# A change to a kernel

A Trainium2 kernel in raw Bass. Each change is traced through the code before it is run; then its result is given, and at the end why.

## The inputs

From the reference program:

~~~python
kernel_name = 'mk_adaln_d2_jaxref_r8_e98f23'
~~~

The reference program's inputs, by name, type and shape:

~~~text
L0_attn_x: float32 [8, 256, 128]
L0_attn_w_q: float32 [128, 1024]
L0_attn_w_kv: float32 [128, 1024]
L0_attn_w_proj: float32 [64, 1]
L0_attn_ln_local_g: float32 [64]
L0_attn_ln_local_b: float32 [64]
L0_attn_ln_global_g: float32 [64]
L0_attn_ln_global_b: float32 [64]
L0_attn_w_out: float32 [1024, 128]
L0_attn_b_out: float32 [128]
L0_ffn_gate_w: float32 [4, 128, 2730]
L0_ffn_gate_b: float32 [4, 2730]
L0_ffn_up_w: float32 [4, 128, 2730]
L0_ffn_up_b: float32 [4, 2730]
L0_ffn_down_w: float32 [4, 2730, 128]
L0_ffn_down_b: float32 [4, 128]
L0_ffn_router_w: float32 [128, 4]
L0_c: float32 [8, 128]
L0_wmod: float32 [128, 768]
L1_attn_Wq: float32 [128, 128]
L1_attn_bq: float32 [128]
L1_attn_Wk: float32 [128, 128]
L1_attn_bk: float32 [128]
L1_attn_Wv: float32 [128, 128]
L1_attn_bv: float32 [128]
L1_attn_Wo: float32 [128, 128]
L1_attn_bo: float32 [128]
L1_attn_rel_bias: float32 [32, 16]
L1_attn_W1: float32 [128, 128]
L1_attn_b1: float32 [128]
L1_attn_W2: float32 [128, 128]
L1_attn_b2: float32 [128]
L1_ffn_Wg: float32 [128, 16]
L1_ffn_w1: float32 [16, 128, 512]
L1_ffn_w2: float32 [16, 512, 128]
L1_c: float32 [8, 128]
L1_wmod: float32 [128, 768]
~~~

## The kernel

This version passes the check below. Parts that the changes do not touch are left out, as marked.

~~~python
from contextlib import ExitStack
import concourse.bass as bass
from concourse import mybir
import numpy as np
F32 = mybir.dt.float32
F32R = mybir.dt.float32r
BF16 = mybir.dt.bfloat16
U32 = mybir.dt.uint32
I32 = mybir.dt.int32
ALU = mybir.AluOpType
ACT = mybir.ActivationFunctionType
X = mybir.AxisListType.X
P = 128
NB, NT, D = 8, 256, 128
TILES = NT // P
TOK = NB * NT
H0, DH0 = 16, 64
HP = H0 // 2
INNER = H0 * DH0
# ... lines 20 to 37 left out
for _name, _width in (("ident", P), ("ones", P), ("before", P), ("mask", 2 * SCOLS), ("cosk", TILES * DH0),
                      ("sink", TILES * DH0), ("rotq", 2 * NT), ("segs", TILES * 32), ("iota", SEG),
# ... lines 40 to 43 left out
def constants():
# ... lines 45 to 57 left out
    freq = (1.0 / np.float32(10000.0) ** (np.arange(0, DH0, 2, dtype=np.float32) / np.float32(DH0))).astype(np.float32)
    angle = (np.arange(NT, dtype=np.float32)[:, None] * freq[None, :]).astype(np.float32)
    angle = np.concatenate([angle, angle], 1)
    sign = np.where(np.arange(DH0) < DH0 // 2, -1.0, 1.0)
    cos, sin = np.cos(angle.astype(np.float64)), np.sin(angle.astype(np.float64)) * sign
    put("cosk", cos.reshape(TILES, P, DH0).transpose(1, 0, 2))
    put("sink", sin.reshape(TILES, P, DH0).transpose(1, 0, 2))
    scale = float(DH0) ** -0.5
# ... lines 66 to 76 left out
class Bank:
# ... lines 78 to 80 left out
    def index(self, name, slot):
        early = [x for x, kind in self.order if kind == "E"]
        late = [x for x, kind in self.order if kind == "L"]
        every = [x for x, _ in self.order]
        ne, nl = len(early), len(late)
        if isinstance(slot, int) and slot <= 0:
            return (slot + 1) * ne + early.index(name)
# ... lines 88 to 96 left out
    def wait_emptied(self, eng, name, slot):
        if not (isinstance(slot, int) and slot < -1):
            eng.wait_ge(self.drained, self.index(name, slot) + 1)
# ... lines 100 to 106 left out
    for slot in range(6, NB + 1):
# ... lines 108 to 116 left out
def known_zero(n):
    return isinstance(n, int) and n <= 0
def layer0_attention(nc, io, keep):
    with ExitStack() as ctx:
# ... lines 121 to 131 left out
        half = sb("half", [P, TILES * H0])
# ... lines 133 to 135 left out
        wproj = sb("wproj", [P, DH0])
        lng = sb("lng", [P, 4, DH0])
# ... lines 138 to 149 left out
        rs = sb("rs", [P, TILES])
# ... lines 151 to 153 left out
        kvr = sb("kvr", [P, TILES, INNER])
        kvs = sb("kvs", [P, TILES, INNER])
        kvc = sb("kvc", [P, TILES, INNER])
        V = sb("V", [P, 2, TILES, INNER])
        wmod = V[:].rearrange("p a t c -> p (a t c)")[:, 0:12 * D].rearrange("p (l n) -> p l n", l=2)
        modr = kvc[0:NB].rearrange("p t c -> p (t c)")[:, 0:12 * D].rearrange("p (l n) -> p l n", l=2)
        mean = sb("mean", [P, TILES, H0])
        ssq = sb("ssq", [P, TILES, H0])
        krs = sb("krs", [P, TILES, H0])
        lg = sb("lg", [P, TILES, H0])
        seg = sb("seg", [H0, 4, NT])
        segm = sb("segm", [H0, 3, NSEG])
        pk = sb("pk", [P, TILES, H0])
        wk = sb("wk", [P, TILES, INNER])
        gc = sb("gc", [P, 4, DH0])
        gsq = sb("gsq", [P, 4, DH0])
        gst = sb("gst", [P, 3, 4])
        gk = sb("gk", [P, 4, DH0])
# ... lines 172 to 217 left out
        ln_step = sem("ln_step")
        ln_rstd = sem("ln_rstd")
        kv_rot = sem("kv_rot")
        kv_a = sem("kv_a"); kv_r = sem("kv_r"); kv_mean = sem("kv_mean"); kv_c = sem("kv_c")
        kv_sq = sem("kv_sq"); kv_ss = sem("kv_ss"); kv_norm = sem("kv_norm")
        lg_mul = sem("lg_mul"); lg_red = sem("lg_red"); seg_step = sem("seg_step"); seg_exp = sem("seg_exp")
        wk_done = sem("wk_done")
# ... lines 225 to 235 left out
        bank1 = Bank(sem("a1_full"), sem("a1_drained"), "hT:E kv01:E kv11:E pkT:E router:L kT0:E kT1:E kT3:E")
        where = {}
        for b, t in ((bank0, A0), (bank1, A1)):
# ... lines 239 to 243 left out
        def _(sp):
# ... lines 245 to 254 left out
            sp.dma_start(lng[:], io["ln"].partition_broadcast(P)).then_inc(w_in, 16)
# ... lines 256 to 260 left out
            w_halves = io["w_q"].rearrange("p (h s d) -> p h s d", s=2, d=DH0 // 2)
            q_halves = wq[:, 1].rearrange("p (h s d) -> p h s d", s=2, d=DH0 // 2)
# ... lines 263 to 270 left out
            for e in range(E0):
                sp.dma_start(io["list0"][e * TOK:(e + 1) * TOK].rearrange("(p a r) d -> p a (r d)", p=P, r=2), zero[:, None, :].broadcast_to([P, TOK // P // 2, 256])).then_inc(filled, 16)
            sp.dma_start(io["list1"][0:TOK].rearrange("(p a r) d -> p a (r d)", p=P, r=2), zero[:, None, :].broadcast_to([P, TOK // P // 2, 256])).then_inc(filled, 16)
            sp.wait_ge(gv_zero, 1)
            def pooled_values(b, bp):
# ... lines 276 to 279 left out
                for g in range(4):
                    for e in range(2):
                        sp.dma_start(gv[16 * e:16 * e + 16, bp, 2 * g:2 * g + 2, e * DH0:(e + 1) * DH0],
# ... lines 283 to 292 left out
        def _(pe):
# ... lines 294 to 310 left out
            def hT_mm(slot, b):
                pe.wait_ge(ln_step, 6 * (b + 1))
# ... lines 313 to 316 left out
            def kv_mm(slot, b, bp, t, n):
                if t == 0 and n == 0:
                    bank1.wait_emptied(pe, "hT", slot)
# ... lines 320 to 322 left out
            def lgT_mm(slot, b):
                pe.wait_ge(lg_red, 2 * (b + 1))
                bank, a = use("lgT", slot)
                for k in range(TILES):
                    mm = pe.transpose(a[0:H0, k * P:(k + 1) * P], lg[:, k, :], ident)
                mm.then_inc(bank.full, 1)
            def pkT_mm(slot, b):
                pe.wait_ge(seg_step, SEG_STEPS * (b + 1))
                bank, a = use("pkT", slot)
                take_waits(pe, taken)
                for k in range(TILES):
                    mm = pe.transpose(a[:, k * H0:(k + 1) * H0], seg[:, 2, k * P:(k + 1) * P], ident[0:H0, 0:H0])
                mm.then_inc(bank.full, 1)
            def G_mm(slot, b):
                pe.wait_ge(wk_done, 2 * (b + 1))
                bank, a = use("G", slot)
                for g in range(4):
                    for k in range(TILES):
                        mm = pe.matmul(a[32 * g:32 * g + 32, 0:256], cst("segs")[:, 32 * k:32 * k + 32],
                                       wk[:, k, 256 * g:256 * g + 256], start=(k == 0), stop=(k == TILES - 1))
# ... lines 343 to 349 left out
            def kT_mm(slot, b, bp, c):
                if c == 0:
                    pe.wait_ge(kv_norm, 6 * (b + 1))
                bank, a = use(f"kT{c}", slot)
                for u in range(2):
                    for k in range(TILES):
                        mm = pe.transpose(a[:, u * NT + k * P:u * NT + (k + 1) * P],
                                          V[:, bp, k, (2 * c + u) * P:(2 * c + u + 1) * P], ident)
# ... lines 358 to 365 left out
            def scores(n, b, bp, hp):
                if hp == 0:
                    bank1.wait_emptied(pe, "kT3", b - 1)
# ... lines 369 to 395 left out
            def av(n, b, bp, hp):
# ... lines 397 to 403 left out
                for t in range(TILES):
                    pe.matmul(O[:, t * P:(t + 1) * P], pT[0:32, pb, t, 3 * P:4 * P], gv[:, bp, hp, :],
                              start=True, stop=False, skip_group_check=True)
                    for e in range(2):
                        for kt, i in enumerate(blocks[t]):
                            mm = pe.matmul(O[:, t * P + e * DH0:t * P + (e + 1) * DH0], pT[:, pb, e, i * P:(i + 1) * P],
                                           V[:, bp, kt, (2 * hp + e) * DH0:(2 * hp + e + 1) * DH0],
# ... lines 411 to 444 left out
            def slot_program(slot, bp):
                heads, early, late, _ = parts(slot)
                np_ = 1 - bp
                for hp in range(HP):
                    n = slot * HP + hp
                    if hp == 0 and early:
# ... lines 451 to 460 left out
                    if last:
                        av(n - 1, slot if hp > 0 else slot - 1, bp if hp > 0 else np_, (hp - 1) % HP)
                    if early and hp == 0:
                        for k in range(2):
                            kv_mm(slot, slot + 1, np_, 0, k)
                    if late and hp == 1:
                        out_mm(slot, slot - 1)
                    if early and hp == 1:
                        for k in range(2):
                            kv_mm(slot, slot + 1, np_, 1, k)
                    if early and hp == 4:
                        lgT_mm(slot, slot + 1)
                    if early and hp == 5:
# ... lines 474 to 480 left out
                    if early and hp == 6:
                        kT_mm(slot, slot + 1, np_, 0)
                        G_mm(slot, slot + 1)
                    if early and hp == 7:
                        for c in range(1, 4):
                            kT_mm(slot, slot + 1, np_, c)
# ... lines 487 to 492 left out
                        q_proj(n + 1, np_, 0)
# ... lines 494 to 498 left out
        def _(act):
# ... lines 500 to 510 left out
            def slot_program(slot, bp):
                heads, early, late, _ = parts(slot)
                np_ = 1 - bp
                b, l = slot + 1, slot - 1
                for hp in range(HP):
                    n = slot * HP + hp
                    if early and hp == 0:
                        bank1.wait_full(act, "hT", slot)
                        if not known_zero(b - 1):
                            act.wait_ge(q_mm, HP * (b - 1))
                        act.copy(hT[:, np_, :], A1[:, 0:NT]).then_inc(bank1.drained, 1)
# ... lines 522 to 541 left out
                    if early and hp in (0, 1):
                        t = hp
                        for k, (bank, a) in enumerate(((bank0, A0), (bank1, A1))):
# ... lines 545 to 548 left out
                    if early and hp in (2, 3):
# ... lines 550 to 552 left out
                    if early and hp == 4:
# ... lines 554 to 564 left out
                    if early and hp == 6:
                        bank0.wait_emptied(act, "G", slot)
                        act.activation(gsq[:], gc[:], ACT.Square).then_inc(g_sq, 1)
                    if early and hp in (6, 7):
                        for c in ((0,) if hp == 6 else (1, 2, 3)):
# ... lines 570 to 573 left out
                            act.copy(kT[:, np_, 2 * c:2 * c + 2, NSEG:KEYS[1]],
# ... lines 575 to 577 left out
        def _(dve):
# ... lines 579 to 584 left out
            dve.memset(half[:], -0.5).then_inc(half_set, 1)
# ... lines 586 to 610 left out
            def mods(b, m):
                return modb[:, bass.ds(b, 1), m * D:(m + 1) * D].broadcast_to([P, TILES, D])
            def layernorm1(b):
                if not known_zero(b):
                    dve.wait_ge(ln_step, 6 * b)
                take_waits(dve, taken)
                xr = rows(xt, b)
                for t in range(TILES):
                    i = dve.bn_stats(bn[:, t, :], xr[:, t, :])
                i.then_inc(ln_step, 1)
                dve.wait_ge(ln_step, 6 * b + 1)
                take_waits(dve, taken)
                for t in range(TILES):
                    i = dve.bn_aggr(mv[:, t, :], bn[:, t, :])
                i.then_inc(ln_step, 1)
                dve.wait_ge(ln_step, 6 * b + 2)
                dve.tensor_scalar(rs[:], mv[:, :, 1], EPS, None, ALU.add).then_inc(ln_step, 1)
            def layernorm1_end(b):
                dve.wait_ge(ln_rstd, b + 1)
                if not known_zero(b):
                    bank1.wait_emptied(dve, "hT", b - 2)
                xr = rows(xt, b)
                for t in range(TILES):
                    i = dve.tensor_scalar(h[:, t, :], xr[:, t, :], mv[:, t, 0:1], rs[:, t:t + 1], ALU.subtract, ALU.mult)
                i.then_inc(ln_step, 1)
                dve.wait_ge(ln_step, 6 * b + 4)
                dve.tensor_tensor(h[:], h[:], mods(b, MCA), ALU.mult).then_inc(ln_step, 1)
                dve.wait_ge(ln_step, 6 * b + 5)
                dve.tensor_tensor(h[:], h[:], mods(b, MSA), ALU.add).then_inc(ln_step, 1)
            def heads_of(a):
                return a.rearrange("p (h d) -> p h d", d=DH0)
            def kv_rotate(slot, b, t):
                bank0.wait_emptied(dve, f"kv{t}0", slot)
                bank1.wait_emptied(dve, f"kv{t}1", slot)
                if not known_zero(b):
                    dve.wait_ge(wk_done, 2 * b)
                dve.tensor_tensor(heads_of(kvr[:, t, :]), heads_of(kvraw[:, t, :]),
                                  cst("cosk")[:, None, t * DH0:(t + 1) * DH0].broadcast_to([P, H0, DH0]),
                                  ALU.mult).then_inc(kv_a, 1)
                dve.wait_ge(kv_a, 2 * b + t + 1)
                dve.wait_ge(kv_rot, 4 * b + 2 * t + 2)
                dve.tensor_tensor(kvr[:, t, :], kvr[:, t, :], kvs[:, t, :], ALU.add).then_inc(kv_r, 1)
                dve.wait_ge(kv_r, 2 * b + t + 1)
                dve.tensor_reduce(mean[:, t, :], heads_of(kvr[:, t, :]), X, ALU.add).then_inc(kv_mean, 1)
            def kv_center(b, t):
                dve.wait_ge(kv_mean, 2 * b + t + 1)
                if not known_zero(b):
                    dve.wait_ge(kv_norm, 6 * b)
                dve.scalar_tensor_tensor(out=heads_of(kvc[:, t, :]), in0=mean[:, t, :, None].broadcast_to([P, H0, DH0]),
                                         scalar=-1.0 / DH0, in1=heads_of(kvr[:, t, :]), op0=ALU.mult,
                                         op1=ALU.add).then_inc(kv_c, 1)
            def kv_variance(b):
                if not known_zero(b):
                    dve.wait_ge(kv_ss, 3 * b)
                for t in range(TILES):
                    dve.wait_ge(kv_sq, 2 * b + t + 1)
                    dve.tensor_reduce(ssq[:, t, :], heads_of(kvs[:, t, :]), X, ALU.add).then_inc(kv_ss, 1)
                dve.wait_ge(kv_ss, 3 * b + 2)
                dve.tensor_scalar(krs[:], ssq[:], 1.0 / DH0, EPS, ALU.mult, ALU.add).then_inc(kv_ss, 1)
            def logits(b):
                for t in range(TILES):
                    dve.wait_ge(lg_mul, 2 * b + t + 1)
                    dve.tensor_reduce(lg[:, t, :], heads_of(wk[:, t, :]), X, ALU.add).then_inc(lg_red, 1)
            def segment_softmax(slot, b):
                bank0.wait_full(dve, "lgT", slot)
                bank1.wait_emptied(dve, "pkT", slot - 1)
                by_seg = lambda a: a.rearrange("h (g s) -> h g s", s=SEG)
                dve.tensor_reduce(segm[:, 0, :], by_seg(A0[0:H0, 0:NT]), X, ALU.max).then_inc(seg_step, 1)
                dve.wait_ge(seg_step, SEG_STEPS * b + 1)
                dve.tensor_tensor(by_seg(seg[:, 0, :]), by_seg(A0[0:H0, 0:NT]),
                                  segm[:, 0, :, None].broadcast_to([H0, NSEG, SEG]),
                                  ALU.subtract).then_inc(bank0.drained, 1)
            def segment_weights(b):
                by_seg = lambda a: a.rearrange("h (g s) -> h g s", s=SEG)
                dve.wait_ge(seg_exp, b + 1)
                dve.tensor_reduce(segm[:, 1, :], by_seg(seg[:, 1, :]), X, ALU.add).then_inc(seg_step, 1)
                dve.wait_ge(seg_step, SEG_STEPS * b + 2)
                dve.reciprocal(segm[:, 2, :], segm[:, 1, :]).then_inc(seg_step, 1)
                dve.wait_ge(seg_step, SEG_STEPS * b + 3)
                dve.tensor_tensor(by_seg(seg[:, 2, :]), by_seg(seg[:, 1, :]),
                                  segm[:, 2, :, None].broadcast_to([H0, NSEG, SEG]), ALU.mult).then_inc(seg_step, 1)
            def weights_back(slot, b):
                bank1.wait_full(dve, "pkT", slot)
                if not known_zero(b):
# ... lines 695 to 700 stand in the diff
                    dve.wait_ge(g_norm, 3 * b)
                G4 = heads_of(A0[:, 0:256])
                dve.tensor_reduce(gst[:, 0, :], G4, X, ALU.add).then_inc(g_step, 1)
                dve.wait_ge(g_step, G_STEPS * b + 1)
                dve.scalar_tensor_tensor(out=gc[:], in0=gst[:, 0, :, None].broadcast_to([P, 4, DH0]), scalar=-1.0 / DH0,
                                         in1=G4, op0=ALU.mult, op1=ALU.add).then_inc(bank0.drained, 1)
                dve.wait_ge(g_sq, b + 1)
                dve.tensor_reduce(gst[:, 1, :], gsq[:], X, ALU.add).then_inc(g_step, 1)
                dve.wait_ge(g_step, G_STEPS * b + 2)
                dve.tensor_scalar(gst[:, 2, :], gst[:, 1, :], 1.0 / DH0, EPS, ALU.mult, ALU.add).then_inc(g_step, 1)
            def pooled_keys(slot, b, bp):
                bank0.wait_full(dve, "gkT", slot)
                if not known_zero(b - 1):
                    dve.wait_ge(s_mm, 2 * HP * (b - 1))
                for u in range(2):
                    i = dve.tensor_copy(kT[:, bp].rearrange("p (g u) k -> p g u k", u=2)[:, :, u, 0:NSEG],
                                        A0[:, u * P:(u + 1) * P].rearrange("p (g s) -> p g s", g=4)[:, :, 0:NSEG])
                i.then_inc(bank0.drained, 1)
            def residual(slot, b):
                bank0.wait_full(dve, "out", slot)
                if not known_zero(b):
                    dve.wait_ge(r_step, R_STEPS * b)
                dve.tensor_tensor(res[:], A0[:, 0:NT].rearrange("p (t d) -> p t d", t=TILES),
                                  bout[:, None, :].broadcast_to([P, TILES, D]), ALU.add).then_inc(bank0.drained, 1)
                bank0.wait_emptied(dve, "out", slot)
                dve.tensor_tensor(res[:], res[:], mods(b, MGA), ALU.mult).then_inc(r_step, 1)
                dve.wait_ge(r_step, R_STEPS * b + 1)
                dve.tensor_tensor(rows(x1, b), rows(xt, b), res[:], ALU.add).then_inc(r_step, 1)
                dve.wait_ge(r_step, R_STEPS * b + 2)
                take_waits(dve, taken)
                for t in range(TILES):
                    i = dve.bn_stats(bn2[:, t, :], rows(x1, b)[:, t, :])
                i.then_inc(r_step, 1)
                dve.wait_ge(r_step, R_STEPS * b + 3)
                take_waits(dve, taken)
                for t in range(TILES):
                    i = dve.bn_aggr(mv2[:, t, :], bn2[:, t, :])
                i.then_inc(r_step, 1)
                dve.wait_ge(r_step, R_STEPS * b + 4)
                dve.tensor_scalar(rs2[:], mv2[:, :, 1], EPS, None, ALU.add).then_inc(r_step, 1)
            def mlp_rows(slot, b):
                dve.wait_ge(ln2_rstd, b + 1)
                if not known_zero(b):
                    dve.wait_ge(scat, 64 * b)
                    bank0.wait_emptied(dve, "h2T", slot - 1)
                for t in range(TILES):
                    i = dve.tensor_scalar(h2[:, t, :], rows(x1, b)[:, t, :], mv2[:, t, 0:1], rs2[:, t:t + 1],
                                          ALU.subtract, ALU.mult)
                i.then_inc(r_step, 1)
                dve.wait_ge(r_step, R_STEPS * b + 6)
                dve.tensor_tensor(h2[:], h2[:], mods(b, MCB), ALU.mult).then_inc(r_step, 1)
                dve.wait_ge(r_step, R_STEPS * b + 7)
                dve.tensor_tensor(h2[:], h2[:], mods(b, MSB), ALU.add).then_inc(h2_done, 1)
            def choose(slot, b):
                T = T_STEPS * b
                bank1.wait_full(dve, "router", slot)
                if known_zero(b):
                    dve.wait_ge(rl_set, 1)
                    dve.wait_ge(seen_zero, 1)
                else:
                    dve.wait_ge(t_step, T)
                dve.tensor_copy(rl[:, :, 0:E0], A1[:, 0:TILES * E0].rearrange("p (t e) -> p t e", t=TILES))\
                    .then_inc(bank1.drained, 1)
                bank1.wait_emptied(dve, "router", slot)
                dve.wait_ge(rl_set, 1)
                take_waits(dve, taken)
                for t in range(TILES):
                    i = dve.max(top[:, t, :], rl[:, t, :])
                i.then_inc(t_step, 1)
                dve.wait_ge(t_step, T + 1)
                dve.wait_ge(rl_set, 1)
                take_waits(dve, taken)
                for t in range(TILES):
                    i = dve.max_index(topi[:, t, :], top[:, t, :], rl[:, t, :])
                i.then_inc(t_step, 1)
                dve.wait_ge(t_step, T + 2)
                dve.tensor_copy(topf[:], topi[:, :, 0:2]).then_inc(t_step, 1)
                dve.tensor_tensor(ew[:, 0, :], top[:, :, 1], top[:, :, 0], ALU.subtract).then_inc(t_step, 1)
                dve.wait_ge(t_step, T + 3)
                for k in range(2):
                    i = dve.tensor_tensor(hot[:, k], cst("iota")[:, None, 0:E0].broadcast_to([P, TILES, E0]),
                                          topf[:, :, k:k + 1].broadcast_to([P, TILES, E0]), ALU.is_equal)
                i.then_inc(t_step, 1)
                dve.wait_ge(t_step, T + 5)
                dve.tensor_tensor(both[:], hot[:, 0], hot[:, 1], ALU.add).then_inc(t_step, 1)
                dve.tensor_copy(seen[:, 0, :], seen[:, TILES, :]).then_inc(t_step, 1)
                dve.wait_ge(t_step, T + 7)
                dve.tensor_tensor(seen[:, 1, :], seen[:, TILES, :], both[:, 0, :], ALU.add).then_inc(t_step, 1)
                dve.wait_ge(t_step, T + 8)
                dve.tensor_tensor(seen[:, 2, :], seen[:, 1, :], both[:, 1, :], ALU.add).then_inc(t_step, 1)
            def list_places(slot, b):
                T = T_STEPS * b
                bank0.wait_full(dve, "pos", slot)
                dve.scalar_tensor_tensor(out=pos[:], in0=cst("iota")[:, None, 0:E0].broadcast_to([P, TILES, E0]),
                                         scalar=float(TOK), in1=A0[:, 0:TILES * E0].rearrange("p (t e) -> p t e", t=TILES),
                                         op0=ALU.mult, op1=ALU.add).then_inc(bank0.drained, 1)
                bank0.wait_emptied(dve, "pos", slot)
                for k in range(2):
                    i = dve.tensor_tensor(hp_[:, k], hot[:, k], pos[:], ALU.mult)
                i.then_inc(t_step, 1)
                dve.wait_ge(t_step, T + 10)
                dve.tensor_reduce(slotf[:], hp_[:], X, ALU.add).then_inc(t_step, 1)
                dve.wait_ge(t_exp, b + 1)
                dve.tensor_scalar(ew[:, 2, :], ew[:, 1, :], 1.0, None, ALU.add).then_inc(t_step, 1)
                dve.wait_ge(t_step, T + 12)
                dve.reciprocal(mixw[:, bass.ds(b * TILES, TILES), 0:1], ew[:, 2, :, None]).then_inc(t_step, 1)
                dve.wait_ge(t_step, T + 13)
                if not known_zero(b):
                    dve.wait_ge(scat, 64 * b)
                dve.tensor_copy(slot_now[:], slotf[:])
                dve.tensor_copy(slots[:, bass.ds(b * TILES, TILES), :], slotf[:].rearrange("p k t -> p t k")).then_inc(slot_out, 1)
                dve.tensor_tensor(mixw[:, bass.ds(b * TILES, TILES), 1:2], mixw[:, bass.ds(b * TILES, TILES), 0:1],
                                  ew[:, 1, :, None], ALU.mult).then_inc(slot_out, 1)
            def slot_program(slot, bp):
                heads, early, late, norm = parts(slot)
                np_ = 1 - bp
                b, l = slot + 1, slot - 1
                for hp in range(HP):
                    n = slot * HP + hp
                    last = heads if hp > 0 else late
                    m, pb = n - 1, (hp - 1) % 2
                    if early and hp == 5:
                        segment_weights(b)
                    if heads:
                        if not (isinstance(n, int) and n < 2):
                            dve.wait_ge(s_exp, 4 * (n - 1))
                        for e in range(2):
                            dve.wait_ge(s_mm, 2 * n + e + 1)
                            for t in range(TILES):
                                i = dve.tensor_reduce(negmax[:, hp % 2, t, e:e + 1], S[:, e, t * KEYS[0]:t * KEYS[0] + KEYS[t]],
                                                      X, ALU.max, negate=True)
                            i.then_inc(s_max, 1)
                    if last:
                        dve.wait_ge(s_exp, 4 * (m + 1))
                        if not (isinstance(m, int) and m < 2):
                            dve.wait_ge(o_norm, m - 1)
                        dve.reciprocal(rZ[:, pb], Z[:, pb]).then_inc(o_recip, 1)
                    if (heads and hp < HP - 1):
                        rotate_queries(n + 1, (hp + 1) % 2)
                    if last:
                        dve.wait_ge(o_mm, m + 1)
                        dve.wait_ge(o_recip, m + 1)
                        if not (isinstance(m, int) and m < 2):
                            dve.wait_ge(aT_mm, m - 1)
                        dve.tensor_tensor(heads_of(att[:, pb].rearrange("p t c -> p (t c)")), heads_of(O[:, 0:NT]),
                                          rZ[:, pb].rearrange("p t e -> p (t e)")[:, :, None].broadcast_to([P, 4, DH0]),
                                          ALU.mult).then_inc(o_norm, 1)
# ... lines 848 to 853 stand in the diff
                    if late and hp == 1:
                        residual(slot, l)
                    if late and hp == 3:
                        mlp_rows(slot, l)
                    if early and hp == 4:
# ... lines 859 to 876 stand in the diff
            def rotate_queries(n, buf):
                dve.wait_ge(q_mm, n + 1)
                if not known_zero(n):
                    dve.wait_ge(q_pad, 2 * n)
                dve.tensor_tensor(qt[:].rearrange("p s q -> p (s q)"), Q[:], cst("rotq"), ALU.mult).then_inc(q_rot, 1)
                dve.wait_ge(q_rot, n + 1)
                if not (isinstance(n, int) and n < 2):
                    dve.wait_ge(s_mm, 2 * (n - 1))
                for e in range(2):
                    r = slice(DH0 * e, DH0 * e + DH0)
                    dve.tensor_tensor(qpad[r, e, buf, :], qt[r, 0, :], qt[r, 1, :], ALU.add).then_inc(q_pad, 1)
            dve.wait_ge(const_in, 16)
            dve.tensor_copy(identb[:], ident).then_inc(cast, 1)
            dve.tensor_copy(maskb[:], cst("mask")).then_inc(cast, 1)
            dve.wait_ge(x_in, 16)
            layernorm1(0)
            dve.wait_ge(modb_in[0], 16)
            layernorm1_end(0)
            dve.wait_ge(w_in, 16 * n_w)
            over_slots(dve, slot_program)
            dve.wait_ge(count_mm, 1)
            dve.tensor_scalar(tilesf[:, 0:E0], Q[:, 0:E0], TT / 2 - 0.5, 1.0 / TT, ALU.add, ALU.mult).then_inc(count_out, 1)
            dve.wait_ge(count_out, 1)
            dve.tensor_copy(tilesi[:], tilesf[:, 0:E0]).then_inc(count_out, 1)
            dve.wait_ge(count_out, 2)
            dve.tensor_scalar(tilesf[:, 0:E0], tilesi[:], 1.0, None, ALU.max)
            dve.memset(tilesf[:, E0:E0 + 1], -1.0).then_inc(count_out, 1)
            for e in range(E0):
                dve.wait_ge(count_out, 3 + e)
                dve.tensor_tensor(tilesf[:, E0 + e + 1:E0 + e + 2], tilesf[:, E0 + e:E0 + e + 1], tilesf[:, e:e + 1],
                                  ALU.add).then_inc(count_out, 1)
            dve.wait_ge(count_out, 3 + E0)
            dve.tensor_copy(keep["ntiles"][:], tilesf[:]).then_inc(count_out, 1)
        @block.gpsimd
        def _(pool):
            pool.wait_ge(w_in, 16 * n_w)
            pool.wait_ge(const_in, 16)
            pool.wait_ge(half_set, 1)
            def heads_of(a):
                return a.rearrange("p (h d) -> p h d", d=DH0)
            def per_head(a):
                return a[:, None, :].broadcast_to([P, H0, DH0])
            def swap_rotate(slot, b, t):
                bank0.wait_emptied(pool, f"kv{t}0", slot)
                bank1.wait_emptied(pool, f"kv{t}1", slot)
                if not known_zero(b):
                    pool.wait_ge(kv_ss, 3 * b)
                to = kvs[:, t, :].rearrange("p (h s d) -> p h s d", s=2, d=DH0 // 2)
                of = kvraw[:, t, :].rearrange("p (h s d) -> p h s d", s=2, d=DH0 // 2)
                for s in range(2):
                    at = t * DH0 + s * 32
                    pool.tensor_tensor(to[:, :, s, :], of[:, :, 1 - s, :],
                                       cst("sink")[:, None, at:at + 32].broadcast_to([P, H0, 32]), ALU.mult).then_inc(kv_rot, 1)
            def logit_products(b, t):
                pool.wait_ge(kv_r, 2 * b + t + 1)
                if not known_zero(b):
                    pool.wait_ge(g_step, G_STEPS * b)
                pool.tensor_tensor(heads_of(wk[:, t, :]), heads_of(kvr[:, t, :]), per_head(wproj[:]), ALU.mult).then_inc(lg_mul, 1)
            def normalise(b, bp):
                pool.wait_ge(kv_ss, 3 * (b + 1))
                pool.tensor_tensor(krs[:].rearrange("p t h -> p (t h)"), krs[:].rearrange("p t h -> p (t h)"),
                                   half[:],
                                   ALU.pow).then_inc(kv_rstd, 1)
                pool.wait_ge(kv_rstd, b + 1)
                if not known_zero(b - 1):
                    pool.wait_ge(o_mm, HP * (b - 1))
                for t in range(TILES):
                    pool.tensor_tensor(heads_of(V[:, bp, t, :]), heads_of(kvc[:, t, :]),
                                       krs[:, t, :, None].broadcast_to([P, H0, DH0]), ALU.mult).then_inc(kv_norm, 1)
                for t in range(TILES):
# ... lines 947 to 956 stand in the diff
                    pool.wait_ge(lg_red, 2 * b + t + 1)
                    pool.tensor_tensor(heads_of(wk[:, t, :]), heads_of(kvr[:, t, :]),
                                       pk[:, t, :, None].broadcast_to([P, H0, DH0]), ALU.mult).then_inc(wk_done, 1)
            def normalise_pooled(slot, b):
                pool.wait_ge(g_step, G_STEPS * (b + 1))
                pool.tensor_tensor(gst[:, 2, :], gst[:, 2, :], half[:, 0:4], ALU.pow).then_inc(g_rstd, 1)
                pool.wait_ge(g_rstd, b + 1)
                if not known_zero(b):
                    pool.wait_ge(gv_in, 128 * b)
                    bank0.wait_emptied(pool, "gkT", slot - 1)
                pool.tensor_tensor(gk[:], gc[:], gst[:, 2, :, None].broadcast_to([P, 4, DH0]), ALU.mult).then_inc(g_norm, 1)
                for k, op in ((2, ALU.mult), (3, ALU.add)):
                    pool.wait_ge(g_norm, 3 * b + k - 1)
                    pool.tensor_tensor(gk[:], gk[:], lng[:, k, None, :].broadcast_to([P, 4, DH0]), op).then_inc(g_norm, 1)
            def slot_program(slot, bp):
                heads, early, late, norm = parts(slot)
                np_ = 1 - bp
                b, l = slot + 1, slot - 1
                for hp in range(HP):
                    n = slot * HP + hp
                    if early and hp in (1, 2):
                        swap_rotate(slot, b, hp - 1)
                        logit_products(b, hp - 1)
# ... lines 980 to 992 stand in the diff
                        take_waits(pool, taken)
                        for k in range(2):
                            for t in range(TILES):
                                pool.indirect_dma_start(io["list0"], bass.IndirectOffsetOnAxis(ap=slot_now[:, k, t:t + 1], axis=0),
                                                        h2[:, t, :], None).then_inc(scat, 16)
                    if early and hp == 6:
                        normalise_pooled(slot, b)
            pool.wait_ge(ln_step, 3)
            pool.tensor_tensor(rs[:], rs[:], half[:, 0:TILES], ALU.pow).then_inc(ln_rstd, 1)
            over_slots(pool, slot_program)
            pool.wait_ge(scat, 64 * NB)
def expert_tiles(eng, ntiles, tile):
    for e in range(E0):
        many = eng.value_load(ntiles[0:1, e:e + 1], min_val=1, max_val=TOK // TT)
        past = eng.value_load(ntiles[0:1, E0 + e:E0 + e + 1], min_val=e - 1, max_val=(E0 - 1) * TOK // TT) + 1 if e else 0
        tile(e, 0, past, True)
        with eng.If(many > 1):
            with eng.Fori(1, many) as t:
                tile(e, t, past + t, False)
    return eng.value_load(ntiles[0:1, 2 * E0:2 * E0 + 1], min_val=E0 - 1, max_val=E0 * TOK // TT)
def layer0_experts(nc, io, keep):
    LAG, BUFS = 3, 4
    with ExitStack() as ctx:
        def sb(name, shape, dt=F32):
            return ctx.enter_context(nc.sbuf_tensor(name, shape, dt))
        def ps(name, shape):
            return ctx.enter_context(nc.psum_tensor(name, shape, F32))
        def sem(name):
            return ctx.enter_context(nc.semaphore(name))
        GATE, UP, DOWN = range(3)
        PIECES = ((0, 2), (2, 8), (8, CH0))
        AHEAD = 2
        ident = keep["const"][:, CONST["ident"][0]:CONST["ident"][0] + P]
        ntiles = keep["ntiles"]
        raw = sb("raw", [P, 2, 3, HIDP])
        wh = sb("wh", [P, 3, HIDP], F32R)
        wl = sb("wl", [P, 3, HIDP], F32R)
        gub = sb("gub", [P, 2, E0 * CH0])
        db = sb("db", [P, E0])
        rows = sb("rows", [P, 2, D])
        xh = sb("xh", [P, TT], F32R)
        xl = sb("xl", [P, TT], F32R)
        sg = sb("sg", [P, BUFS, TT])
        hid = sb("hid", [P, BUFS, TT])
        hh = sb("hh", [P, BUFS, TT], F32R)
        hl = sb("hl", [P, BUFS, TT], F32R)
        yT = sb("yT", [P, TT])
        y = sb("y", [P, 2, D])
        GU = [ps(f"GU{k}", [P, 512]) for k in range(BUFS)]
        XT = ps("XT", [P, 512])
        YT = ps("YT", [P, 512])
        OUT = ps("OUT", [P, 512])
        taken = sem("taken"); bias_in = sem("bias_in"); raw_in = [sem(f"raw_in{k}") for k in range(len(PIECES))]
        split = sem("split"); split_act = sem("split_act"); split_dve = sem("split_dve")
        rows_in = sem("rows_in"); xT_mm = sem("xT_mm"); x_hi = sem("x_hi"); x_lo = sem("x_lo")
        gu_mm = sem("gu_mm"); silu = sem("silu"); hid_done = sem("hid_done"); hid_hi = sem("hid_hi"); hid_lo = sem("hid_lo")
        down_mm = sem("down_mm"); yT_out = sem("yT_out"); yT_mm = sem("yT_mm"); y_done = sem("y_done"); y_out = sem("y_out")
        block = ctx.enter_context(nc.Block())
        def wait_buffer(eng, used, n, c):
            earlier = n * CH0 + c - (1 if c < 2 else BUFS - 1)
            if not known_zero(earlier):
                eng.wait_ge(used, earlier)
        def wait_weights(eng, n, e, c):
            for k, (start, end) in enumerate(PIECES):
                if c in (start, start + 1):
                    eng.wait_ge(raw_in[k], 16 * (e + 1))
            if not known_zero(n):
                eng.wait_ge(down_mm, CH0 * (n - 1) + c + 1)
        @block.sync
        def _(sp):
            sp.dma_start(gub[:], io["gate_up_b"]).then_inc(bias_in, 16)
            sp.dma_start(db[:], io["down_b"]).then_inc(bias_in, 16)
# ... lines 1065 to 1261 left out
    def wait_emptied(self, eng, name, slot):
        eng.wait_ge(self.drained, self.index(name, slot) + 1)
def over_rows(eng, slot_program):
    for slot in range(-1, LOOP_FROM):
# ... lines 1266 to 1269 left out
    for slot in range(LOOP_FROM + 4, NB + 2):
# ... lines 1271 to 1277 left out
def layer1_attention(nc, io, keep):
    with ExitStack() as ctx:
# ... lines 1280 to 1297 left out
        half = sb("half1", [P, TILES])
# ... lines 1299 to 1311 left out
        V = sb("V_1", [P, 2, 2, D])
# ... lines 1313 to 1406 left out
        def _(pe):
# ... lines 1408 to 1436 left out
            def av(n, slot, b, bp, u):
# ... lines 1438 to 1443 left out
                for e in range(2):
                    hh = 2 * pair + e
                    to = qb * D + hh * DH1
                    for kb in range(2):
                        mm = pe.matmul(O[bp][:, to:to + DH1], pT[:, u % 2, (2 * e + kb) * P:(2 * e + kb + 1) * P],
                                       V[:, bp, kb, hh * DH1:(hh + 1) * DH1], start=(kb == 0), stop=(kb == 1), skip_group_check=True)
# ... lines 1450 to 1520 left out
        def _(act):
# ... lines 1522 to 1524 left out
            def slot_program(slot, bp):
                heads, E, A, Bp = phases(slot)
                np_ = 1 - bp
                b, l, m = slot + 1, slot - 1, slot - 2
                for u in range(UNITS):
# ... lines 1530 to 1584 left out
                    if E and u == 11:
# ... lines 1586 to 1588 left out
                        act.copy(qn[:, np_, :].rearrange("p (r c) -> p r c", c=16), by_position(qkvs[:, Q_, :])).then_inc(reord, 1)
# ... lines 1590 to 1592 left out
                    if E and u == 13:
# ... lines 1594 to 1596 left out
                        act.copy(V[:, np_].rearrange("p k f -> p (k f)"), TE[:, 0:NT]).then_inc(bankE.drained, 1)
            over_rows(act, slot_program)
        @block.gpsimd
        def _(pool):
# ... lines 1601 to 1611 left out
            def slot_program(slot, bp):
                heads, E, A, Bp = phases(slot)
                np_ = 1 - bp
                b, l, m = slot + 1, slot - 1, slot - 2
                def rstd(out, var, done):
                    pool.tensor_tensor(out[:], var, half[:], ALU.pow).then_inc(done, 1)
                for u in range(UNITS):
# ... lines 1619 to 1638 left out
                    if E and u in (11, 12, 14, 15):
# ... lines 1640 to 1646 left out
                        for e in range(4):
                            hh = 4 * g + e
                            op = pool.tensor_tensor(kpad[:, np_, hh, :].rearrange("p (r c) -> p r c", c=16),
                                                    qkvs[:, K_, :].rearrange("p (c r) -> p r c", r=16),
                                                    cst("headmask")[:, hh:hh + 1, None].broadcast_to([P, 16, 16]), ALU.mult)
# ... lines 1652 to 1656 left out
        def _(dve):
            dve.memset(half[:], -0.5)
            dve.memset(seen[:], 0.0).then_inc(half_set, 1)
            dve.wait_ge(half_set, 1)
            def mods(b, m):
                return modb[:, bass.ds(b, 1), m * D:(m + 1) * D].broadcast_to([P, TILES, D])
# ... lines 1663 to 1665 left out
            def normalised(out, of, mv, rs):
                for t in range(TILES):
                    op = dve.tensor_scalar(out[:, t, :], of[:, t, :], mv[:, t, 0:1], rs[:, t:t + 1], ALU.subtract, ALU.mult)
# ... lines 1669 to 1683 left out
            def step_e(slot, b, k):
# ... lines 1685 to 1695 left out
                if k == 1:
                    weights = keep["mixw"][:, bass.ds(b * TILES, TILES), :]
                    op = dve.tensor_tensor(ya[:], ya[:], weights[:, :, :, None].broadcast_to([P, TILES, 2, D]), ALU.mult)
                elif k == 2:
                    op = dve.tensor_tensor(mixed[:], ya[:, :, 0, :], ya[:, :, 1, :], ALU.add)
                elif k == 3:
                    op = dve.tensor_tensor(mixed[:], mixed[:], modg[:, bass.ds(b, 1), :].broadcast_to([P, TILES, D]), ALU.mult)
# ... lines 1703 to 1716 left out
                elif k == 11:
                    op = dve.tensor_tensor(rows(hk, b), h[:], b2[:, 0:1, :].broadcast_to([P, TILES, D]), ALU.add)
                op.then_inc(dE, 1)
            def step_a(slot, l, lp, k):
# ... lines 1721 to 1749 left out
                elif k == 6:
                    op = dve.tensor_tensor(ab[:], a[:], b2[:, 1:2, :].broadcast_to([P, TILES, D]), ALU.add)
# ... lines 1752 to 1758 left out
            iota = cst("iota")[:, None, :].broadcast_to([P, TILES, E1])
            LOC, VALID, NEAR, BACK, AWAY = range(5)
            def step_b(slot, m, k):
# ... lines 1762 to 1802 left out
                elif k == 11:
                    op = dve.tensor_tensor(lm[:], rl[:], top[:, :, 0:1].broadcast_to([P, TILES, E1]), ALU.subtract)
                elif k == 12:
                    op = dve.tensor_tensor(hot[:], iota, topf[:, :, None].broadcast_to([P, TILES, E1]), ALU.is_equal)
# ... lines 1807 to 1861 left out
            def steps(slot, lp, half):
                _, E, A, Bp = phases(slot)
                b, l, m = slot + 1, slot - 1, slot - 2
                if Bp:
                    for k in at_b_of_a.get(half, ()):
                        step_a(slot, m, None, k)
                    for k in at_b.get(half, ()):
                        step_b(slot, m, k)
                if E:
                    for k in at_e.get(half, ()):
                        step_e(slot, b, k)
                if A:
                    for k in at_a.get(half, ()):
# ... lines 1875 to 1908 left out
def layer1_experts(nc, io, keep):
    CH = HID1 // P
    with ExitStack() as ctx:
# ... lines 1912 to 2010 left out
        def _(dve):
# ... lines 2012 to 2022 left out
            def last(b, k, j):
# ... lines 2024 to 2027 left out
                dve.tensor_tensor(out[:, k], back[:, k], factor[:, :, None].broadcast_to([P, TILES, D]), ALU.mult).then_inc(step, 1)
                dve.wait_ge(step, 3 * b + 1)
                dve.tensor_tensor(out[:, k], out[:, k], modg[:, bass.ds(b, 1), :].broadcast_to([P, TILES, D]), ALU.mult).then_inc(step, 1)
# ... lines 2031 to 2066 left out
def layout(nc, inputs):
    a = {k: np.ascontiguousarray(v) for k, v in inputs.items()}
    laid = {
# ... lines 2070 to 2074 left out
        "w_proj": a["L0_attn_w_proj"].reshape(DH0),
# ... lines 2076 to 2087 left out
    wk, wq, wv = (by_width(a[f"L1_attn_W{k}"].T, 1) for k in "kqv")
    laid["w6"] = np.stack([wk, wq, wv, by_width(a["L1_attn_Wo"].T, 0), a["L1_attn_W1"].T, a["L1_attn_W2"].T], 1)
# ... lines 2090 to 2128 left out
~~~

## The check

Each version is built for the chip and then run in the instruction-level simulator with its race detector on. The run must end, and the outputs must be finite and agree with the reference within bounds. A version can fail by a data race, a semaphore race, a deadlock, NaN or inf, wrong values, a read of memory that it has not written, or a refusal by the build. The simulator fills memory that was never written with NaN and refuses most reads of bytes that still belong to an earlier tile. The race detector takes semaphore waits and drains, with what follows from them, as order. Queue order serves between TensorE's matmuls and transposes, except in the row-tile case below; on another engine it does not order a compute instruction's write after an earlier compute instruction's read, whatever the distance. It also counts as data races, when nothing orders them, two engines on one PSUM bank and 32-partition quadrant, reads included; two matmuls from different row tiles of one tiling mode into one bank and quadrant; and two Pool instructions in which different Q7 cores both read or both write the same 16 partitions, the cores being counted from each operand's start partition. A wait on an engine's compute instruction covers its earlier compute instructions. Most reads of SBUF or PSUM bytes last written under another tensor's name are refused, padding included.

## Change 1, to the kernel above

~~~diff
--- before.py
+++ after.py
@@ -695,6 +695,15 @@
                     dve.wait_ge(wk_done, 2 * b)
                 dve.tensor_copy(pk[:], A1[:, 0:TILES * H0].rearrange("p (t h) -> p t h", t=TILES))\
                     .then_inc(bank1.drained, 1)
+            def first_row_share(slot, bp):
+                bank1.wait_emptied(dve, "pkT", slot)
+                for t in range(TILES):
+                    dve.tensor_tensor(heads_of(wk[:, t, :]), heads_of(kvr[:, t, :]),
+                                      pk[:, t, :, None].broadcast_to([P, H0, DH0]), ALU.mult).then_inc(wk_done, 1)
+                for t in range(TILES):
+                    dve.wait_ge(kv_norm, 3 + t)
+                    dve.tensor_tensor(heads_of(V[:, bp, t, :]), heads_of(V[:, bp, t, :]),
+                                      lng[:, 1, None, :].broadcast_to([P, H0, DH0]), ALU.add).then_inc(kv_norm, 1)
             def pooled_norm(slot, b):
                 bank0.wait_full(dve, "G", slot)
                 if not known_zero(b):
@@ -848,6 +857,8 @@
                     if early and hp in (1, 2):
                         kv_rotate(slot, b, hp - 1)
                         kv_center(b, hp - 1)
+                    if norm and hp == 2:
+                        layernorm1(slot + 2)
                     if early and hp == 3:
                         logits(b)
                         kv_variance(b)
@@ -859,18 +870,18 @@
                         segment_softmax(slot, b)
                     if early and hp == 5:
                         weights_back(slot, b)
+                    if early and hp == 5 and known_zero(b):
+                        first_row_share(slot, np_)
                     if late and hp == 5:
                         choose(slot, l)
                     if late and hp == 6:
                         list_places(slot, l)
-                    if norm and hp == 5:
-                        layernorm1(slot + 2)
+                    if early and hp == 6:
+                        pooled_norm(slot, b)
                     if norm and hp == 6:
                         if isinstance(slot, int) and slot == -1:
                             dve.wait_ge(modb_in[1], 16)
                         layernorm1_end(slot + 2)
-                    if early and hp == 6:
-                        pooled_norm(slot, b)
                     if early and hp == 7:
                         pooled_keys(slot, b, np_)
                         rotate_queries(n + 1, 0)
@@ -947,10 +958,11 @@
                     pool.wait_ge(kv_norm, 6 * b + 1 + t)
                     pool.tensor_tensor(heads_of(V[:, bp, t, :]), heads_of(V[:, bp, t, :]), per_head(lng[:, 0, :]),
                                        ALU.mult).then_inc(kv_norm, 1)
-                for t in range(TILES):
-                    pool.wait_ge(kv_norm, 6 * b + 3 + t)
-                    pool.tensor_tensor(heads_of(V[:, bp, t, :]), heads_of(V[:, bp, t, :]), per_head(lng[:, 1, :]),
-                                       ALU.add).then_inc(kv_norm, 1)
+                if not known_zero(b):
+                    for t in range(TILES):
+                        pool.wait_ge(kv_norm, 6 * b + 3 + t)
+                        pool.tensor_tensor(heads_of(V[:, bp, t, :]), heads_of(V[:, bp, t, :]), per_head(lng[:, 1, :]),
+                                           ALU.add).then_inc(kv_norm, 1)
             def weigh(slot, b):
                 bank1.wait_emptied(pool, "pkT", slot)
                 for t in range(TILES):
@@ -980,13 +992,13 @@
                     if late and hp == 2:
                         pool.wait_ge(r_step, R_STEPS * l + 5)
                         pool.tensor_tensor(rs2[:], rs2[:], half[:, 0:TILES], ALU.pow).then_inc(ln2_rstd, 1)
+                    if norm and hp == 3:
+                        pool.wait_ge(ln_step, 6 * (slot + 2) + 3)
+                        pool.tensor_tensor(rs[:], rs[:], half[:, 0:TILES], ALU.pow).then_inc(ln_rstd, 1)
                     if early and hp == 3:
                         normalise(b, np_)
-                    if early and hp == 5:
+                    if early and hp == 5 and not known_zero(b):
                         weigh(slot, b)
-                    if norm and hp == 5:
-                        pool.wait_ge(ln_step, 6 * (slot + 2) + 3)
-                        pool.tensor_tensor(rs[:], rs[:], half[:, 0:TILES], ALU.pow).then_inc(ln_rstd, 1)
                     if late and hp == 6:
                         pool.wait_ge(slot_out, 2 * (l + 1))
                         pool.wait_ge(filled, 16 * (E0 + 1))
~~~

### Trace

1. Hunks, in order.
 - Hunk 1 adds a DVE function `first_row_share`. It reads `kvr`, `pk`, `V`, `lng[:, 1]`, writes `wk` and `V[:, bp]`, waits on `bank1.drained` and `kv_norm`, and increments `wk_done` twice and `kv_norm` twice.
 - Hunk 2 puts `layernorm1(slot + 2)` on DVE at hp 2 (`bn`, `mv`, `rs`, `ln_step`).
 - Hunk 3 removes it from hp 5, calls `first_row_share` at hp 5 when `known_zero(b)`, and puts `pooled_norm` ahead of `layernorm1_end` at hp 6.
 - Hunk 4 makes the Pool's `ADD` into `V` conditional on `not known_zero(b)`.
 - Hunk 5 moves the Pool's `rs` power from hp 5 to hp 3, ahead of `normalise`, and skips `weigh` when `known_zero(b)`.

2. When does the new branch run? `b = slot + 1` and `known_zero` asks for an integer `n <= 0`, so it runs only in slot -1, with b = 0. `early` must hold there, since row 0's keys have to be made before slot 0.

3. New operands. `lng` is loaded by `sp.dma_start(lng[:], ...)` under `w_in`, and DVE passes `dve.wait_ge(w_in, 16 * n_w)` before `over_slots`. All operands are SBUF tensors over 128 partitions starting at 0, so the two inputs share a quadrant. DVE has `mult` and `add` in `tensor_tensor`. Legal.

4. `wk` on DVE: is the overwrite ordered after the reads by `logits(0)` on the same queue? The removed Pool form had `pool.wait_ge(lg_red, 2 * b + t + 1)`; the new one has no such line. The order comes another way: `lgT_mm` has `pe.wait_ge(lg_red, 2 * (b + 1))`, that is 2, then raises `bank0.full`, and `segment_softmax` does `bank0.wait_full(dve, "lgT", slot)` before hp 5. Both reductions are finished by then. The Pool's earlier writes of `wk` are covered by the `lg_mul` waits in `logits`.

5. `pk` and `kvr`: the copy into `pk` increments `bank1.drained`, and `bank1.wait_emptied(dve, "pkT", slot)` opens the new function. `kvr` was completed under `kv_r`, on which DVE waited before each `tensor_reduce`. Reads covered.

6. `wk_done`: DVE makes it 1 and 2, and `G_mm` for b = 0 waits for 2. The Pool's next increments come from `weigh` for b = 1, behind `bank1.wait_emptied(pool, "pkT", 0)`, which DVE raises a slot later. `kv_rotate` for b = 1 waits for `wk_done` 2 before overwriting `kvr`. No foreign increment can reach these counts early.

7. `kv_norm` for b = 0, by hand. The Pool in `normalise(0, np_)` issues: scale t=0 → 1, scale t=1 → 2, then after `wait_ge(kv_norm, 1)` gain t=0 → 3, and after `wait_ge(kv_norm, 2)` gain t=1 → 4. The adds that made 5 and 6 are now on DVE.
 - DVE t=0: `dve.wait_ge(kv_norm, 3 + t)` waits for 3, which means scale 0, scale 1 and gain 0 are done. It adds and does `.then_inc(kv_norm, 1)`.
 - DVE t=1: waits for 4.

8. Which increments can meet that wait for 4? One set is the Pool's four. Another is the Pool's first three plus DVE's own t=0 add: the wait for 3 does not require gain t=1, so DVE may increment while gain t=1 is still running. Then the count is 4 with `V[:, bp, 1, :]` not yet multiplied by `lng[:, 0]`. In the earlier code all six increments came from the Pool queue, where gain t=1 stood before add t=0; that single source is gone.

9. Does something else put gain t=1 before DVE's t=0 add? DVE's road to hp 5 is `logits`, `kv_variance`, `segment_softmax`, `segment_weights`, `weights_back`. These wait on `lg_mul`, `kv_sq`, `kv_ss`, `seg_step`, `seg_exp`, `bank0.full`, `bank1.full`. `lg_mul` comes from the Pool before `normalise`. `seg_exp` follows the segment softmax, and `pkT_mm` waits on `seg_step`; the printed lines do not tie either to `kv_norm`. `kT_mm`, which waits for `kv_norm` 6, is at hp 6. The Pool's `ln_rstd` increment now stands before `normalise` and is only awaited at hp 6. Some ACT and PE lines around hp 4 and 5 are left out, but nothing printed supplies the order. The ambiguity stands: a semaphore race on `kv_norm`, with a data race on `V[:, bp, 1, :]` as its consequence if the count is met the wrong way.

10. Later waits on `kv_norm`: `kT_mm` needs 6, which needs all six increments whatever their order. For b = 1 the Pool waits for 7 after `kv_ss` 6, which DVE raises after its slot -1 work, so DVE's two increments are in. Only the wait for 4 is ambiguous.

11. `layernorm1` at hp 2: its opening `wait_ge(ln_step, 6 * b)` covers the previous readers of `mv` and `rs`, all in `layernorm1_end`. For slot -1 the wait is for 6, reached by `layernorm1_end(0)` before the loop. `hT_mm` waits only for at least `6 * (b + 1)`, and DVE alone raises `ln_step`. Closed.

12. Pool `rs` power at hp 3 waits for `6 * (slot + 2) + 3`, which is 9 in slot -1, made by DVE at hp 2. Of the Pool's work on row b, DVE needs only `kv_rot` there, issued at hp 1 and 2. No cycle.

13. `pooled_norm` before `layernorm1_end`: it waits on G, on `g_sq` and on its own steps. G needs `wk_done`, finished at hp 5 by DVE in slot -1 and by the Pool later. None needs `layernorm1_end` of that slot. Closed. The Pool without `weigh` in slot -1 rewrites `wk` for b = 1 only after `wait_ge(g_step, G_STEPS * b)`, behind G's reads.

14. Weighing: one fault, the wait for `kv_norm` 4 in `first_row_share`, which the Pool's fourth increment or DVE's own can satisfy. It depends on no particular timing for its existence, whereas wrong data or a reported data race would need gain t=1 to be late. The forecast is a semaphore race.

Verdict before the run: it fails with a semaphore race (chance of passing: 8 in 100).

### Result

The version failed with a semaphore race.

~~~text
SemaphoreRace: DVE (I-4009) waits for semaphore $134 kv_norm >= 4, which can be met by Pool (I-6422) (incremented it to 4) and also by DVE (I-4007) (incremented it to 5): on hardware the wait may pass after either.
~~~

## Trying a fix

Step 8 found it: the wait for `kv_norm` >= 4 is the t = 1 pass of `dve.wait_ge(kv_norm, 3 + t)`. Pool I-6422 is gain t = 1; DVE I-4007 is the t = 0 add. DVE must await all four Pool increments before its first add.

~~~diff
--- before.py
+++ after.py
@@ -701,6 +701,6 @@
                     dve.tensor_tensor(heads_of(wk[:, t, :]), heads_of(kvr[:, t, :]),
                                       pk[:, t, :, None].broadcast_to([P, H0, DH0]), ALU.mult).then_inc(wk_done, 1)
-                for t in range(TILES):
-                    dve.wait_ge(kv_norm, 3 + t)
+                dve.wait_ge(kv_norm, 4)
+                for t in range(TILES):
                     dve.tensor_tensor(heads_of(V[:, bp, t, :]), heads_of(V[:, bp, t, :]),
                                       lng[:, 1, None, :].broadcast_to([P, H0, DH0]), ALU.add).then_inc(kv_norm, 1)
~~~

Before DVE's first add only the Pool has raised `kv_norm`, so the count of 4 means both gains, and increments 5 and 6 come after the wait. The Pool reaches those gains at hp 3 once `kv_ss` is 3, which DVE raises at hp 3, so no cycle appears. The waits for 6 keep their totals. The remaining risk is a second fault in left-out lines around the moved layer norm or `pooled_norm`. Chance of passing: 88 in 100.

The patched version passed the check.

The run confirms that one wait for 4 ahead of both adds clears the reported race and that no second fault shows in the simulator; the patched version was not run on a chip. It cures the fault and keeps every hunk, none of which was tested alone. It gives up the freedom to issue DVE's t = 0 add before Pool's t = 1 gain has finished; a semaphore of its own for DVE's adds might keep it, with the later waits on `kv_norm` adapted; that was not run.

## Why change 1 failed

The rule is the message's: a wait that different increments can meet is refused. An increment that a `>=` wait does not count is safe once it is ordered after that wait, or after the increments that the wait counts. The increment of DVE's t = 0 add was ordered after neither; in the patched version both of DVE's adds come after the wait.

The result on a chip could be wrong: were the gain of t = 1 late, DVE would read and write `V[:, bp, 1, :]` before Pool has scaled it. The architecture page of the Trainium skill says that engines run in parallel and synchronize only through semaphores, so nothing printed orders the pair. Not run. In the kernel before the change all six increments came from Pool, in its queue order.

The trace in hindsight. The forecast was right, and by the right cause. Steps 7 to 9 decided it, and they hold. Step 11 has one false clause, that the previous readers of `mv` and `rs` are all in `layernorm1_end`: the last line of `layernorm1` reads `mv[:, :, 1]` and Pool's power reads `rs`. Both are finished before `layernorm1_end` uses them, through `ln_step` and `ln_rstd`, so its conclusion holds. Step 13's list of waits leaves out `dve.wait_ge(g_norm, 3 * b)`, which asks only for Pool's work on earlier rows. Step 9 left some ACT and PE lines around hp 4 and 5 open; the message settles that they do not order Pool's gain of t = 1 before DVE's first add. The other new accesses that steps 4 to 6 and 11 to 13 closed, `wk`, `pk`, `ln_step` and the earlier `pooled_norm`, remain in the patched version, whose pass agrees with them in the simulator.

To carry over. When part of a semaphore's increments moves to a second engine, check each wait on it for whether an increment of one engine, the waiting engine's own included, can stand in for a missing one of the other.
